# A change to a kernel

A Trainium2 kernel in Tile for eight cores. Each change is traced through the code before it is run; then its result is given, and at the end why.

## The inputs

From the reference program:

~~~python
kernel_name = 'mk_adaln_d1_jaxref_r8_046fdc'
~~~

The reference program's inputs, by name, type and shape, before any split over the cores:

~~~text
L0_attn_hidden_states: bfloat16 [2, 512, 512]
L0_attn_w_qa: bfloat16 [512, 192]
L0_attn_g_qa: bfloat16 [192]
L0_attn_w_qb: bfloat16 [192, 6144]
L0_attn_w_kva: bfloat16 [512, 128]
L0_attn_g_kva: bfloat16 [64]
L0_attn_w_kvb: bfloat16 [64, 8192]
L0_attn_w_o: bfloat16 [4096, 512]
L0_ffn_lora_A: bfloat16 [8, 16, 512]
L0_ffn_lora_B: bfloat16 [8, 512, 16]
L0_ffn_W: bfloat16 [512, 512]
L0_ffn_bias: bfloat16 [512]
L0_ffn_lora_weights: bfloat16 [8]
L0_c: bfloat16 [2, 512]
L0_wmod: bfloat16 [512, 3072]
~~~

## The kernel

This version passes the check below.

~~~python
import numpy as np
import ml_dtypes
import concourse.bass as bass
import concourse.tile as tile
from concourse import mybir
from concourse.libnrt import (
    TRN2_NUM_CORES_PER_NODE,
    PhysicalAddress,
    get_dma_mask_from_physical,
    logical_to_physical_core_id,
)
BF = mybir.dt.bfloat16
F32 = mybir.dt.float32
AF = mybir.ActivationFunctionType
ALU = mybir.AluOpType
NODE = TRN2_NUM_CORES_PER_NODE
QK = 192
LN_EPS = 1e-5
RMS_EPS = 1e-6
def input_shard_spec():
    heads = ("core_b", "hbm")
    return {
        "L0_attn_hidden_states": ("core_a", heads, None),
        "L0_attn_w_qb": (None, heads),
        "L0_attn_w_kvb": (None, heads),
        "L0_attn_w_o": (heads, None),
        "L0_c": ("core_a", None),
    }
def _rope_tables():
    inv = 1.0 / 10000.0 ** (np.arange(0, 64, 2, dtype=np.float32) / 64.0)
    freqs = np.outer(np.arange(512, dtype=np.float32), inv).astype(np.float32)
    emb = np.concatenate([freqs, freqs], -1)
    cos = np.cos(emb)
    sin = np.sin(emb)
    sin[:, :32] *= -1.0
    return cos, sin
def _q_tables():
    cos, sin = _rope_tables()
    c2 = np.concatenate([cos.T, cos.T], 0)
    s2 = np.concatenate([sin.T, sin.T], 0)
    return np.concatenate([c2, s2], 1).astype(ml_dtypes.bfloat16)
def _k_tables():
    cos, sin = _rope_tables()
    return np.concatenate([cos, sin], 1).astype(np.float32)
def _bits(mask):
    return [e for e in range(16) if mask >> e & 1]
def _spread(src, dsts, per):
    taken, out = 0, []
    for d in dsts:
        mine = [e for e in _bits(get_dma_mask_from_physical(src, d)) if not taken >> e & 1][:per]
        assert len(mine) == per
        m = sum(1 << e for e in mine)
        taken |= m
        out.append(m)
    return out
def _chip(arm):
    base = arm.logical - arm.logical % 8
    phys = [logical_to_physical_core_id(lg % NODE, arm.node_id_4 & 1, trn_type="TRN2")
            for lg in range(base, base + 8)]
    return arm.logical % 8, phys
def _send(arm, phys, to, mask, src, dst, sem):
    return bass.RemoteDMATransfer(
        dma_engine_mask=mask, srcs=[src],
        dsts=[bass.Dst(dst, rid=arm.pa.rid, pnc=PhysicalAddress.from_phys(phys[to]).pnc, write_sem=sem)],
        alu_op=bass.HOSTGEN_ALU_COPY)
def kernel(tc, ins, outs):
    from contextlib import ExitStack
    with ExitStack() as st:
        _kernel(st, tc, ins, outs)
def _kernel(st, tc, ins, outs):
    nc = tc.nc
    ET = mybir.EngineType
    x_d = ins["L0_attn_hidden_states"]
    c_d = ins["L0_c"]
    wmod_d = ins["L0_wmod"]
    wqa_d = ins["L0_attn_w_qa"]
    wkva_d = ins["L0_attn_w_kva"]
    gqa_d = ins["L0_attn_g_qa"]
    gkva_d = ins["L0_attn_g_kva"]
    wqb_d = ins["L0_attn_w_qb"]
    wkvb_d = ins["L0_attn_w_kvb"]
    wo_d = ins["L0_attn_w_o"]
    la_d = ins["L0_ffn_lora_A"]
    lb_d = ins["L0_ffn_lora_B"]
    fw_d = ins["L0_ffn_W"]
    fb_d = ins["L0_ffn_bias"]
    lw_d = ins["L0_ffn_lora_weights"]
    out_d = outs[0]
    qt_const = nc.inline_tensor(_q_tables(), name="qtab")
    kt_const = nc.inline_tensor(_k_tables(), name="ktab")
    sb = st.enter_context(tc.sbuf_pool(name="sb", bufs=1))
    psS = st.enter_context(tc.psum_pool(name="psS", bufs=2))
    psA = st.enter_context(tc.psum_pool(name="psA", bufs=2))
    psO = st.enter_context(tc.psum_pool(name="psO", bufs=2))
    def T(shape, dt, name):
        return sb.tile(shape, dt, name=name)
    def PS(dt=F32):
        return psS.tile([128, 1024 if dt == F32 else 2048], dt, name="ps_s", tag="s")
    def PA(dt=F32):
        return psA.tile([128, 512 if dt == F32 else 1024], dt, name="ps_a", tag="a")
    def PO(dt=F32):
        return psO.tile([128, 512 if dt == F32 else 1024], dt, name="ps_o", tag="o")
    x = T([128, 512], BF, "x")
    cT = T([128, 4], BF, "cT")
    wmC = T([128, 4, 512], BF, "wmC")
    wmS = T([128, 4, 512], BF, "wmS")
    wmG = T([128, 4, 512], BF, "wmG")
    wmB = T([128, 4, 1536], BF, "wmB")
    wqa = T([128, 4, 192], BF, "wqa")
    wkva = T([128, 4, 128], BF, "wkva")
    wqb = T([96, 2, 8, 192], BF, "wqb")
    wkvb = T([128, 4, 256], BF, "wkvb")
    wo = T([128, 8, 512], BF, "wo")
    qtab = T([128, 2, 512], BF, "qtab")
    ktab = T([128, 128], F32, "ktab")
    gq_b = T([128, 192], BF, "gq_b")
    gk_b = T([128, 64], BF, "gk_b")
    lA = T([128, 512], BF, "lA")
    lB = [T([128, 8, 16], BF, "lB%d" % i) for i in range(4)]
    fW = T([128, 4, 512], BF, "fW")
    coef = T([128, 1], BF, "coef")
    fb = T([1, 512], BF, "fb")
    snd = T([128, 584], BF, "snd")
    kv = T([128, 4, 584], BF, "kv")
    recv = [T([128, 4, 256], BF, "recv%d" % i) for i in range(2)]
    fin = [T([128, 8, 256], BF, "fin%d" % i) for i in range(2)]
    part = [T([128, 4, 2, 128], BF, "part%d" % i) for i in range(2)]
    res = [T([128, 256], BF, "res%d" % i) for i in range(2)]
    cc = st.enter_context(tc.collective(
        replica_groups=[list(range(8))],
        shared_outs=[kv[:], recv[0][:], recv[1][:], fin[0][:], fin[1][:]], sems=5))
    st.enter_context(tc.manual_schedule(engines={ET.PE, ET.Activation, ET.DVE, ET.Pool, ET.SP}))
    nc.scalar.preload_act_table_set("natural_log_exp_and_others")
    nc.scalar.dma_start(out=cT[:], in_=c_d[0, :].rearrange("(p j) -> p j", p=128))
    wm_v = wmod_d[:, :].rearrange("(p j) f -> p j f", p=128)
    nc.sync.dma_start(out=x[:], in_=x_d[0, :, :])
    nc.sync.dma_start(out=wmS[:], in_=wm_v[:, :, 0:512])
    nc.sync.dma_start(out=wmC[:], in_=wm_v[:, :, 512:1024])
    nc.sync.dma_start(out=wqa[:], in_=wqa_d[:, :].rearrange("(p j) f -> p j f", p=128))
    nc.sync.dma_start(out=wkva[:], in_=wkva_d[:, :].rearrange("(p j) f -> p j f", p=128))
    nc.sync.dma_start(out=wqb[:], in_=wqb_d[:, :].rearrange("(k p) (h c) -> p k h c", p=96, h=8))
    for e in range(2):
        nc.sync.dma_start(out=wkvb[64 * e:64 * e + 64, :, :],
                          in_=wkvb_d[:, :].rearrange("l (r e c) -> e l r c", r=4, e=2)[e])
    nc.sync.dma_start(out=qtab[:], in_=qt_const[:, :].rearrange("p (a t) -> p a t", a=2))
    ident_t = T([128, 128], BF, "ident")
    ident = ident_t[:]
    ones = T([128, 128], BF, "ones")
    nc.vector.memset(ones[:], 1.0)
    nc.gpsimd.affine_select(out=ident, in_=ones[:], pattern=[[-1, 128]], base=0, channel_multiplier=1,
                            compare_op=ALU.is_equal, fill=0.0)
    pid = nc.gpsimd.partition_id()
    nc.gpsimd.dma_start(out=ktab[:], in_=kt_const[bass.ds((pid % 4) * 128, 128), :])
    nc.gpsimd.dma_start(out=gq_b[:], in_=gqa_d[:].partition_broadcast(128))
    nc.gpsimd.dma_start(out=gk_b[:], in_=gkva_d[:].partition_broadcast(128))
    nc.gpsimd.dma_start(out=coef[:], in_=lw_d[:].unsqueeze(1).to_broadcast([8, 16]))
    eps = T([128, 2], F32, "eps")
    nc.vector.memset(eps[:, 0:1], LN_EPS)
    nc.vector.memset(eps[:, 1:2], 1e-18)
    nc.vector.memset(snd[:], 1.0)
    sig = T([128, 4], F32, "sig")
    siluT = T([128, 4], BF, "siluT")
    nc.scalar.activation(sig[:], cT[:], AF.Exp, scale=-1.0)
    nc.vector.tensor_scalar(sig[:], sig[:], 1.0, None, ALU.add)
    nc.vector.reciprocal(sig[:], sig[:])
    silf = T([128, 4], F32, "silf")
    sil2 = T([128, 4, 2], BF, "sil2")
    nc.vector.tensor_tensor(silf[:], cT[:], sig[:], ALU.mult)
    nc.vector.tensor_copy(siluT[:], silf[:])
    nc.vector.tensor_copy(sil2[:, :, 0], siluT[:])
    nc.vector.tensor_tensor(sil2[:, :, 1], silf[:], siluT[:], ALU.subtract)
    def h4(ap):
        return ap.rearrange("p (h q) -> p q h", q=4)
    def modcols(ps, n, w):
        for kc in range(4):
            for j in range(4):
                nc.tensor.matmul(ps[:, n + kc:n + kc + 1], lhsT=w(j, kc), rhs=siluT[:, j:j + 1],
                                 start=(j == 0), stop=(j == 3))
    def gatecols(ps, n, w):
        for kc in range(4):
            for j in range(4):
                nc.tensor.matmul(ps[:, n + 2 * kc:n + 2 * kc + 2], lhsT=w(j, kc), rhs=sil2[:, j, :],
                                 start=(j == 0), stop=(j == 3))
    def lnstats(src, tag):
        s6 = T([128, 6], F32, "s6" + tag)
        mv = T([128, 2], F32, "mv" + tag)
        rs = T([128, 1], F32, "rs" + tag)
        nc.vector.bn_stats(s6[:], src)
        nc.vector.bn_aggr(mv[:], s6[:])
        nc.scalar.activation(rs[:], mv[:, 1:2], AF.Ln, bias=eps[:, 0:1])
        nc.scalar.activation(rs[:], rs[:], AF.Exp, scale=-0.5)
        return mv, rs
    mv, rs = lnstats(x[:], "1")
    xn = T([128, 512], BF, "xn")
    xnT = T([128, 4, 128], BF, "xnT")
    hT = T([128, 4, 128], BF, "hT")
    nc.vector.tensor_scalar(xn[:], x[:], mv[:, 0:1], rs[:, 0:1], ALU.subtract, ALU.mult)
    xps = PO(BF)
    for j in range(4):
        nc.tensor.transpose(xps[:, j * 128:(j + 1) * 128], h4(xn[:])[:, j, :], ident)
    nc.scalar.copy(xnT[:], xps[:, 0:512].rearrange("p (j t) -> p j t", j=4))
    ms = PO()
    modcols(ms, 0, lambda j, kc: h4(wmS[:, j, :])[:, kc, :])
    sa = T([128, 4], F32, "sa")
    ca1 = T([128, 4], F32, "ca1")
    nc.vector.tensor_copy(sa[:], ms[:, 0:4])
    mc = PA()
    modcols(mc, 0, lambda j, kc: h4(wmC[:, j, :])[:, kc, :])
    nc.vector.tensor_scalar(ca1[:], mc[:, 0:4], 1.0, None, ALU.add)
    for j in range(4):
        nc.vector.tensor_scalar(hT[:, j, :], xnT[:, j, :], ca1[:, j:j + 1], sa[:, j:j + 1], ALU.mult, ALU.add)
    def warm(n):
        w = PA()
        for _ in range(n):
            nc.tensor.matmul(w[:], lhsT=ident, rhs=xn[:], start=True, stop=True)
    z = PS()
    for j in range(4):
        nc.tensor.matmul(z[:, 0:192], lhsT=hT[:, j, :], rhs=wqa[:, j, :], start=(j == 0), stop=(j == 3))
    for j in range(4):
        nc.tensor.matmul(z[:, 192:256], lhsT=hT[:, j, :], rhs=wkva[:, j, 0:64], start=(j == 0), stop=(j == 3))
    z2 = PA()
    for j in range(4):
        nc.tensor.matmul(z2[:, 0:64], lhsT=hT[:, j, :], rhs=wkva[:, j, 64:128], start=(j == 0), stop=(j == 3))
    zq, zk, zr = z[:, 0:192], z[:, 192:256], z2[:, 0:64]
    ssq = T([128, 2], F32, "ssq")
    junk = T([128, 256], BF, "junk")
    rinv = T([128, 2], F32, "rinv")
    kin = T([128, 192], BF, "kin")
    qc = T([128, 192], BF, "qc")
    kr1 = T([128, 64], F32, "kr1")
    kr2 = T([128, 64], F32, "kr2")
    nc.scalar.activation(junk[:, 0:192], zq, AF.Square, scale=192.0 ** -0.5, accum_out=ssq[:, 0:1])
    nc.scalar.activation(junk[:, 192:256], zk, AF.Square, scale=64.0 ** -0.5, accum_out=ssq[:, 1:2])
    nc.vector.tensor_tensor(kr1[:], zr, ktab[:, 0:64], ALU.mult)
    nc.vector.tensor_tensor(kr2[:, 0:32], zr[:, 32:64], ktab[:, 64:96], ALU.mult)
    nc.vector.tensor_tensor(kr2[:, 32:64], zr[:, 0:32], ktab[:, 96:128], ALU.mult)
    nc.vector.tensor_tensor(kin[:, 64:128], kr1[:], kr2[:], ALU.add)
    nc.scalar.activation(rinv[:], ssq[:], AF.Ln, bias=eps[:, 1:2])
    nc.scalar.activation(rinv[:], rinv[:], AF.Exp, scale=0.5)
    nc.vector.tensor_scalar(rinv[:], rinv[:], RMS_EPS, None, ALU.add)
    nc.vector.reciprocal(rinv[:], rinv[:])
    nc.vector.scalar_tensor_tensor(
        kin[:].rearrange("p (a c) -> p a c", a=3)[:, 0:3:2, :], zk.unsqueeze(1).to_broadcast([128, 2, 64]),
        rinv[:, 1:2], gk_b[:].unsqueeze(1).to_broadcast([128, 2, 64]), ALU.mult, ALU.mult)
    nc.vector.scalar_tensor_tensor(qc[:], zq, rinv[:, 0:1], gq_b[:], ALU.mult, ALU.mult)
    wqT = T([128, 8, 2, 96], BF, "wqT")
    wkT = T([128, 8, 64], BF, "wkT")
    wvT = T([128, 8, 64], BF, "wvT")
    WA = T([96, 2, 8, 64], BF, "WA")
    WR = T([96, 2, 8, 64], BF, "WR")
    WB = T([96, 2, 8, 64], BF, "WB")
    for k in range(2):
        nc.gpsimd.tensor_copy(WR[:, k, :, :], wqb[:, k, :, 128:192])
        nc.gpsimd.tensor_copy(WB[:, k, :, 0:32], wqb[:, k, :, 160:192])
        nc.gpsimd.tensor_copy(WB[:, k, :, 32:64], wqb[:, k, :, 128:160])
    nc.gpsimd.tensor_copy(snd[:, 512:576], kin[:, 0:64])
    def wq_half(half):
        ps = PS(BF)
        pv = ps[:, 0:768].rearrange("p (h k c) -> p h k c", h=4, k=2)
        for h in range(4):
            for k in range(2):
                nc.tensor.transpose(pv[:, h, k, :], wqb[:, k, 4 * half + h, 0:128], ident[0:96, 0:96])
        return pv
    pv0 = wq_half(0)
    warm(2)
    tk = PO(BF)
    for e in range(2):
        nc.tensor.transpose(tk[:, e * 128:e * 128 + 128], kin[:, 64 - 64 * e:192 - 64 * e], ident)
    tq = PO(BF)
    for k in range(2):
        nc.tensor.transpose(tq[0:96, k * 128:(k + 1) * 128], qc[:, k * 96:(k + 1) * 96], ident)
    nc.scalar.copy(snd[:, 256:512], tk[:, 0:256])
    nc.vector.tensor_copy(snd[0:96, 0:256], tq[0:96, 0:256])
    for arm in tc.SwitchCoreId([ET.Pool], n=4 * NODE):
        rank, phys = _chip(arm)
        b0 = rank - rank % 4
        masks = _spread(phys[rank], phys[b0:b0 + 4], 4)
        cc.remote_dma_fused([_send(arm, phys, b0 + j, masks[j], snd[:], kv[:, rank % 4, :], cc.sems[0].sem)
                             for j in range(4)])
    cc.wait_inc(cc.sems[0], 16, acquire=[kv[:]])
    nc.gpsimd.memset(wo[0:1, 0, 0:2], 0.0)
    nc.sync.dma_start(out=wo[:], in_=wo_d[:, :].rearrange("(h p) f -> p h f", p=128))
    nc.sync.dma_start(out=wmG[:], in_=wm_v[:, :, 1024:1536])
    nc.sync.dma_start(out=wmB[:], in_=wm_v[:, :, 1536:3072])
    nc.sync.dma_start(out=fb[:], in_=fb_d[:].unsqueeze(0))
    nc.sync.dma_start(out=fW[:], in_=fw_d[:, :].rearrange("(c p) f -> p c f", p=128))
    for oc in range(4):
        nc.sync.dma_start(out=lB[oc][:], in_=lb_d[:, oc * 128:(oc + 1) * 128, :].rearrange("n p r -> p n r"))
    nc.sync.dma_start(out=lA[:], in_=la_d[:, :, :].rearrange("n r f -> (n r) f"))
    nc.vector.tensor_copy(wqT[:, 0:4, :, :], pv0)
    warm(1)
    pv1 = wq_half(1)
    ps = PO(BF)
    for r in range(4):
        nc.tensor.transpose(ps[:, r * 128:(r + 1) * 128], wkvb[:, r, 0:128], ident)
    nc.scalar.copy(wqT[:, 4:8, :, :], pv1)
    nc.vector.tensor_copy(wkT[:], ps[:, 0:512].rearrange("p (h l) -> p h l", h=8))
    mps = PS()
    for k in range(2):
        for h in range(8):
            nc.tensor.matmul(mps[0:96, k * 512 + (h ^ 1) * 64:k * 512 + (h ^ 1) * 64 + 64],
                             lhsT=wqT[:, h, k, :], rhs=wkT[:, h, :], start=True, stop=True)
    for k, cp in ((0, nc.vector.tensor_copy), (1, nc.scalar.copy)):
        cp(WA[:, k, :, :], mps[0:96, k * 512:(k + 1) * 512].rearrange("p (h c) -> p h c", h=8))
    ps = PO(BF)
    for r in range(4):
        nc.tensor.transpose(ps[:, r * 128:(r + 1) * 128], wkvb[:, r, 128:256], ident)
    nc.vector.tensor_copy(wvT[:], ps[:, 0:512].rearrange("p (h l) -> p h l", h=8))
    warm(3)
    Q = T([128, 8, 512], BF, "Q")
    O = T([128, 4, 8, 64], BF, "O")
    OT = T([128, 4, 512], BF, "OT")
    L = T([128, 8, 4], F32, "L")
    Wvo = T([128, 4, 512], BF, "Wvo")
    ga = T([128, 4], F32, "ga")
    Ps = {}
    def qcT(k):
        return kv[0:96, :, k * 128:(k + 1) * 128]
    def KT(h, kt):
        return kv[:, kt, 256 + 128 * (h % 2):384 + 128 * (h % 2)]
    def qproj(r):
        t1 = sb.tile([128, 512], BF, name="t1", tag="t1", bufs=2)
        t2 = sb.tile([128, 512], BF, name="t2", tag="t2", bufs=2)
        a, rr, b = PA(), PA(), PO()
        for dst, w in ((rr, WR), (b, WB), (a, WA)):
            for k in range(2):
                nc.tensor.matmul(dst[:], lhsT=w[:, k, 2 * r:2 * r + 2, :].rearrange("p h c -> p (h c)"), rhs=qcT(k),
                                 start=(k == 0), stop=(k == 1))
        nc.vector.tensor_tensor(t1[:], rr[:], qtab[:, 0, :], ALU.mult)
        nc.vector.tensor_tensor(t2[:], b[:], qtab[:, 1, :], ALU.mult)
        nc.scalar.copy(Q[64:128, 2 * r, :], a[64:128, :])
        nc.scalar.copy(Q[0:64, 2 * r + 1, :], a[0:64, :])
        nc.vector.tensor_tensor(Q[0:64, 2 * r, :], t1[0:64, :], t2[0:64, :], ALU.add)
        nc.vector.tensor_tensor(Q[64:128, 2 * r + 1, :], t1[64:128, :], t2[64:128, :], ALU.add)
    def S(h, half):
        if half == 0:
            Ps[h] = sb.tile([128, 4, 512], BF, name="P", tag="P", bufs=3)
        s = PS()
        for i in range(2):
            kt = 2 * half + i
            nc.tensor.matmul(s[:, i * 512:(i + 1) * 512], lhsT=KT(h, kt), rhs=Q[:, h, :], start=True, stop=True)
        nc.scalar.activation(Ps[h][:, 2 * half:2 * half + 2, :], s[:].rearrange("p (k t) -> p k t", k=2),
                             AF.Exp, scale=QK ** -0.5)
    def PV(h):
        P = Ps.pop(h)
        o = PO()
        ov = o[:, 0:260].rearrange("p (q f) -> p q f", q=4)
        for qt in range(4):
            for kt in range(4):
                nc.tensor.matmul(ov[:, qt, :], lhsT=P[:, kt, qt * 128:(qt + 1) * 128],
                                 rhs=kv[:, kt, 512:577], start=(kt == 0), stop=(kt == 3))
        nc.vector.reciprocal(L[:, h, :], ov[:, :, 64])
        nc.vector.tensor_tensor(O[:, :, h, :], ov[:, :, 0:64],
                                L[:, h, :].unsqueeze(2).to_broadcast([128, 4, 64]), ALU.mult)
    def otrans(r):
        ps = PO(BF)
        for qt in range(4):
            nc.tensor.transpose(ps[:, qt * 128:(qt + 1) * 128],
                                O[:, qt, 2 * r:2 * r + 2, :].rearrange("p e l -> p (e l)"), ident)
        nc.vector.tensor_copy(OT[:, r, :], ps[:, 0:512])
    def wvo(r):
        ps = PO()
        for e in range(2):
            nc.tensor.matmul(ps[64 * e:64 * e + 64, :], lhsT=wvT[:, 2 * r + e, :], rhs=wo[:, 2 * r + e, :],
                             start=True, stop=True)
        nc.vector.tensor_copy(Wvo[:, r, :], ps[:])
    def gatecol(ps, dst, tag):
        src_t = T([128, 4], F32, "gs" + tag)
        src = src_t[:]
        nc.vector.tensor_reduce(src, ps.rearrange("p (k c) -> p k c", c=2), mybir.AxisListType.X, ALU.add)
        sg = T([128, 4], F32, "sg" + tag)
        mg = T([128, 4], F32, "mg" + tag)
        nc.vector.tensor_scalar(sg[:], src, 0.0, 0.5, ALU.is_ge, ALU.subtract)
        nc.scalar.activation(mg[:], src, AF.Abs, scale=2.0)
        nc.vector.scalar_tensor_tensor(dst, mg[:], 0.5, sg[:], ALU.max, ALU.mult)
    def acc(ps, hc, rs):
        for r in rs:
            nc.tensor.matmul(ps[:, 0:512], lhsT=h4(Wvo[:, r, :])[:, hc, :], rhs=OT[:, r, :],
                             start=(r == 0), stop=(r == 3))
    def evac(ps, hc):
        dst = part[hc // 2][:, :, hc % 2, :]
        src = ps[:, 0:512].rearrange("p (j t) -> p j t", j=4)
        if hc % 2 == 0:
            nc.scalar.mul(dst, src, ga[:, hc:hc + 1])
        else:
            nc.vector.tensor_scalar(dst, src, ga[:, hc:hc + 1], None, ALU.mult)
    cb1 = T([128, 4], F32, "cb1")
    gb = T([128, 4], F32, "gb")
    cs = T([128, 4, 2], BF, "cs")
    fbz = T([128, 4, 2], BF, "fbz")
    crow = T([2, 512], BF, "crow")
    rsum = T([2, 128], BF, "rsum")
    sel = T([2, 128], BF, "sel")
    zo = T([128, 2], BF, "zo")
    dg = T([128, 4, 128], BF, "dg")
    BT = T([128, 512], BF, "BT")
    W2u = T([128, 4, 512], BF, "W2u")
    W2 = T([128, 4, 512], BF, "W2")
    coef2 = T([128, 1], F32, "coef2")
    nc.gpsimd.memset(fbz[:], 0.0)
    nc.gpsimd.memset(sel[:], 0.0)
    nc.gpsimd.memset(sel[0:1, :], 1.0)
    nc.gpsimd.memset(zo[:, 0:1], 0.0)
    nc.gpsimd.memset(zo[:, 1:2], 1.0)
    def mod_ga():
        g = PO()
        gatecols(g, 0, lambda j, kc: h4(wmG[:, j, :])[:, kc, :])
        gatecol(g[:, 0:8], ga[:], "a")
    def mod_gb():
        g = PO()
        gatecols(g, 0, lambda j, kc: wmB[:, j, 1024 + kc * 128:1152 + kc * 128])
        gatecol(g[:, 0:8], gb[:], "b")
        for oc in range(4):
            nc.gpsimd.tensor_scalar(dg[:, oc, :], ident, gb[:, oc:oc + 1], None, ALU.mult)
    def mod_sb():
        m = PO()
        modcols(m, 0, lambda j, kc: h4(wmB[:, j, 0:512])[:, kc, :])
        for oc in range(4):
            nc.tensor.matmul(m[:, 4 + oc:5 + oc], lhsT=fb[0:1, oc * 128:(oc + 1) * 128], rhs=ones[0:1, 0:1],
                             start=True, stop=True)
        nc.vector.tensor_copy(cs[:, :, 0], m[:, 0:4])
        nc.vector.tensor_copy(fbz[:, :, 0], m[:, 4:8])
    def mod_cb():
        m = PO()
        modcols(m, 0, lambda j, kc: h4(wmB[:, j, 512:1024])[:, kc, :])
        nc.vector.tensor_scalar(cb1[:], m[:, 0:4], 1.0, None, ALU.add)
        nc.vector.tensor_scalar(cs[:, :, 1], cb1[:], -1.0 / 512, None, ALU.mult)
        nc.vector.tensor_scalar(coef2[:], coef[:], 2.0, None, ALU.mult)
    def w_bt():
        ps = PO()
        for oc in range(4):
            nc.tensor.matmul(ps[:, oc * 128:(oc + 1) * 128], lhsT=lB[oc][:].rearrange("p n r -> p (n r)"),
                             rhs=dg[:, oc, :], start=True, stop=True)
        nc.vector.tensor_scalar(BT[:], ps[:], coef2[:, 0:1], None, ALU.mult)
    def w_eff(kc):
        ps = PO()
        nc.tensor.matmul(ps[:], lhsT=h4(lA[:])[:, kc, :], rhs=BT[:], start=True, stop=False)
        for oc in range(4):
            nc.tensor.matmul(ps[:, oc * 128:(oc + 1) * 128], lhsT=h4(fW[:, oc, :])[:, kc, :],
                             rhs=dg[:, oc, :], start=False, stop=(oc == 3))
        (nc.scalar.copy if kc == 1 else nc.vector.tensor_copy)(W2u[:, kc, :], ps[:])
        nc.vector.tensor_scalar(W2[:, kc, :], W2u[:, kc, :], cb1[:, kc:kc + 1], None, ALU.mult)
    def w_rows():
        ps = PO()
        for kc in range(4):
            nc.tensor.matmul(ps[0:2, :], lhsT=cs[:, kc, :], rhs=W2u[:, kc, :], start=(kc == 0), stop=False)
        for oc in range(4):
            nc.tensor.matmul(ps[0:2, oc * 128:(oc + 1) * 128], lhsT=fbz[:, oc, :], rhs=dg[:, oc, :],
                             start=False, stop=(oc == 3))
        nc.vector.tensor_copy(crow[:], ps[0:2, :])
    qproj(0)
    qproj(1)
    S(0, 0)
    S(0, 1)
    qproj(2)
    S(1, 0)
    PV(0)
    S(1, 1)
    wvo(0)
    qproj(3)
    S(2, 0)
    PV(1)
    mod_ga()
    S(2, 1)
    wvo(1)
    otrans(0)
    S(3, 0)
    PV(2)
    mod_gb()
    S(3, 1)
    wvo(2)
    S(4, 0)
    PV(3)
    mod_sb()
    S(4, 1)
    wvo(3)
    otrans(1)
    S(5, 0)
    PV(4)
    mod_cb()
    S(5, 1)
    w_bt()
    S(6, 0)
    PV(5)
    S(6, 1)
    w_eff(0)
    otrans(2)
    S(7, 0)
    PV(6)
    S(7, 1)
    a01 = [PA(), PA()]
    for hc in range(2):
        acc(a01[hc], hc, range(3))
    a23 = [PS(), None]
    acc(a23[0], 2, range(3))
    PV(7)
    a23[1] = PS()
    acc(a23[1], 3, range(2))
    LO, HI = 1e-30, 1e30
    lc = T([128, 32], F32, "lc")
    bad = T([128, 32], BF, "bad")
    flag = T([1, 1], mybir.dt.int32, "flag")
    Lf = L[:].rearrange("p h q -> p (h q)")
    nc.vector.tensor_scalar(lc[:], Lf, LO, HI, ALU.max, ALU.min)
    nc.vector.tensor_tensor(bad[:], lc[:], Lf, ALU.not_equal)
    otrans(3)
    acc(a23[1], 3, [2])
    bps = PO()
    nc.tensor.matmul(bps[0:1, 0:32], lhsT=ones[:, 0:1], rhs=bad[:], start=True, stop=True)
    nc.vector.tensor_reduce(flag[:], bps[0:1, 0:32], mybir.AxisListType.X, ALU.max)
    for hc in range(4):
        acc((a01 + a23)[hc], hc, [3])
        evac((a01 + a23)[hc], hc)
    redo = nc.values_load(flag[0:1, 0:1], engines=[ET.PE, ET.Activation, ET.DVE, ET.Pool, ET.SP],
                          skip_runtime_bounds_check_because="only compared with zero")
    Pf = T([128, 512], BF, "Pf")
    PfT = T([128, 4, 128], BF, "PfT")
    nmx = T([128, 1], F32, "nmx")
    li = T([128, 1], F32, "li")
    with tc.If(redo != 0, preferred_fallthrough_block=False):
        with tc.For_i(0, 4, 1, hint_engines=()) as r:
            with tc.For_i(0, 4, 1, hint_engines=()) as qt:
                for e in range(2):
                    s = PO()
                    off = 256 + 128 * e
                    nc.tensor.matmul(s[:, 0:512],
                                     lhsT=Q[:].rearrange("p h t -> p (h t)")[:, bass.ds(r * 1024 + qt * 128 + e * 512, 128)],
                                     rhs=kv[:, :, off:off + 128], start=True, stop=True)
                    nc.vector.tensor_reduce(nmx[:], s[:, 0:512], mybir.AxisListType.X, ALU.max)
                    nc.vector.tensor_scalar(nmx[:], nmx[:], -QK ** -0.5, None, ALU.mult)
                    nc.scalar.activation(Pf[:], s[:, 0:512], AF.Exp, scale=QK ** -0.5, bias=nmx[:, 0:1])
                    tp = PO(BF)
                    for kt in range(4):
                        nc.tensor.transpose(tp[:, kt * 128:(kt + 1) * 128], Pf[:, kt * 128:(kt + 1) * 128], ident)
                    nc.vector.tensor_copy(PfT[:], tp[:, 0:512].rearrange("p (k q) -> p k q", k=4))
                    o = PO()
                    for kt in range(4):
                        nc.tensor.matmul(o[:, 0:65], lhsT=PfT[:, kt, :], rhs=kv[:, kt, 512:577],
                                         start=(kt == 0), stop=(kt == 3))
                    nc.vector.reciprocal(li[:], o[:, 64:65])
                    nc.vector.tensor_scalar(
                        O[:].rearrange("p q h l -> p (q h l)")[:, bass.ds(qt * 512 + r * 128 + e * 64, 64)],
                        o[:, 0:64], li[:, 0:1], None, ALU.mult)
        for r in range(4):
            otrans(r)
        for hc in range(4):
            p = PS()
            acc(p, hc, range(4))
            evac(p, hc)
    for arm in tc.SwitchCoreId([ET.Pool], n=4 * NODE):
        rank, phys = _chip(arm)
        b0 = rank - rank % 4
        masks = _spread(phys[rank], phys[b0:b0 + 4], 4)
        for half in range(2):
            cc.remote_dma_fused([_send(arm, phys, b0 + j, masks[j], part[half][:, j, :, :],
                                       recv[half][:, rank % 4, :], cc.sems[1 + half].sem)
                                 for j in range(4)])
    w_eff(1)
    w_eff(2)
    w_eff(3)
    w_rows()
    x2T = [T([128, 2, 128], BF, "x2T%d" % i) for i in range(2)]
    x2 = T([128, 512], F32, "x2")
    for half in range(2):
        xs = PA()
        for j in range(2):
            nc.tensor.matmul(xs[:, j * 128:(j + 1) * 128], lhsT=h4(x[:])[:, 2 * half + j, :], rhs=ident,
                             start=(j == 0), stop=False)
        cc.wait_inc(cc.sems[1 + half], 16, acquire=[recv[half][:]])
        for s in range(4):
            nc.tensor.matmul(xs[:, 0:256], lhsT=ident, rhs=recv[half][:, s, :], start=False, stop=(s == 3))
        cp = nc.scalar.copy if half == 0 else nc.vector.tensor_copy
        cp(x2T[half][:], xs[:, 0:256].rearrange("p (j t) -> p j t", j=2))
    x2r = PS()
    x2v = PO()
    y = PS()
    for j in range(4):
        nc.tensor.matmul(h4(x2r[:, 0:512])[:, j, :], lhsT=x2T[j // 2][:, j % 2, :], rhs=ident,
                         start=(j == 0), stop=(j == 3))
    rp = PA()
    for j in range(4):
        nc.tensor.matmul(rp[0:2, 0:128], lhsT=zo[:], rhs=x2T[j // 2][:, j % 2, :], start=(j == 0), stop=(j == 3))
    nc.scalar.copy(rsum[:], rp[0:2, 0:128])
    mv2, rs2 = lnstats(x2r[:, 0:512], "2")
    nc.tensor.matmul(x2v[:], lhsT=sel[:], rhs=crow[:], start=True, stop=False)
    for j in range(4):
        nc.tensor.matmul(h4(x2v[:])[:, j, :], lhsT=x2T[j // 2][:, j % 2, :], rhs=ident,
                         start=False, stop=(j == 3))
    nc.scalar.copy(x2[:], x2v[:])
    for half in range(2):
        yh = y[:, half * 512:half * 512 + 256]
        for j in range(4):
            nc.tensor.matmul(yh, lhsT=x2T[j // 2][:, j % 2, :],
                             rhs=W2[:, j, half * 256:(half + 1) * 256], start=(j == 0), stop=False)
        nc.tensor.matmul(yh, lhsT=rsum[:], rhs=crow[:, half * 256:(half + 1) * 256], start=False, stop=True)
    for half in range(2):
        nc.vector.scalar_tensor_tensor(res[half][:], y[:, half * 512:half * 512 + 256], rs2[:, 0:1],
                                       x2[:, half * 256:(half + 1) * 256], ALU.mult, ALU.add)
    for arm in tc.SwitchCoreId([ET.Pool, ET.SP], n=4 * NODE):
        rank, phys = _chip(arm)
        mask = get_dma_mask_from_physical(phys[rank], phys[0])
        mask = sum(1 << e for e in _bits(mask)[:8])
        for half in range(2):
            cc.remote_dma_fused([_send(arm, phys, 0, mask, res[half][:], fin[half][:, rank, :],
                                       cc.sems[3 + half].sem)])
        if rank == 0:
            for half in range(2):
                cc.wait_inc(cc.sems[3 + half], 64, acquire=[fin[half][:]])
                nc.sync.dma_start(
                    out=out_d[:, :, half * 256:(half + 1) * 256].rearrange("b (t p) f -> p (b t) f", p=128),
                    in_=fin[half][:])
~~~

## The check

Each version is built for the chip and then run in the instruction-level simulator with its race detector on. The run must end, and the outputs must be finite and agree with the reference within bounds. A version can fail by a data race, a semaphore race, a deadlock, NaN or inf, wrong values, a read of memory that it has not written, or a refusal by the build. The simulator fills memory that was never written with NaN and refuses most reads of bytes that still belong to an earlier tile. Tile gives a tile its slot at its first write; tiles of one tag take their slots in the order in which the code first writes them, while other ready work may be reordered; a deadlock over slots is found when the kernel is built.

## Change 1, to the kernel above

~~~diff
--- before.py
+++ after.py
@@ -120,15 +120,17 @@
     fW = T([128, 4, 512], BF, "fW")
     coef = T([128, 1], BF, "coef")
     fb = T([1, 512], BF, "fb")
-    snd = T([128, 584], BF, "snd")
-    kv = T([128, 4, 584], BF, "kv")
+    sndq = T([96, 256], BF, "sndq")
+    sndk = T([128, 328], BF, "sndk")
+    qv = T([96, 4, 256], BF, "qv")
+    kv = T([128, 4, 328], BF, "kv")
     recv = [T([128, 4, 256], BF, "recv%d" % i) for i in range(2)]
     fin = [T([128, 8, 256], BF, "fin%d" % i) for i in range(2)]
     part = [T([128, 4, 2, 128], BF, "part%d" % i) for i in range(2)]
     res = [T([128, 256], BF, "res%d" % i) for i in range(2)]
     cc = st.enter_context(tc.collective(
         replica_groups=[list(range(8))],
-        shared_outs=[kv[:], recv[0][:], recv[1][:], fin[0][:], fin[1][:]], sems=5))
+        shared_outs=[qv[:], kv[:], recv[0][:], recv[1][:], fin[0][:], fin[1][:]], sems=6))
     st.enter_context(tc.manual_schedule(engines={ET.PE, ET.Activation, ET.DVE, ET.Pool, ET.SP}))
     nc.scalar.preload_act_table_set("natural_log_exp_and_others")
     nc.scalar.dma_start(out=cT[:], in_=c_d[0, :].rearrange("(p j) -> p j", p=128))
@@ -157,7 +159,7 @@
     eps = T([128, 2], F32, "eps")
     nc.vector.memset(eps[:, 0:1], LN_EPS)
     nc.vector.memset(eps[:, 1:2], 1e-18)
-    nc.vector.memset(snd[:], 1.0)
+    nc.vector.memset(sndk[:], 1.0)
     sig = T([128, 4], F32, "sig")
     siluT = T([128, 4], BF, "siluT")
     nc.scalar.activation(sig[:], cT[:], AF.Exp, scale=-1.0)
@@ -190,37 +192,40 @@
         nc.scalar.activation(rs[:], mv[:, 1:2], AF.Ln, bias=eps[:, 0:1])
         nc.scalar.activation(rs[:], rs[:], AF.Exp, scale=-0.5)
         return mv, rs
+    ms = PO()
+    modcols(ms, 0, lambda j, kc: h4(wmS[:, j, :])[:, kc, :])
     mv, rs = lnstats(x[:], "1")
     xn = T([128, 512], BF, "xn")
     xnT = T([128, 4, 128], BF, "xnT")
     hT = T([128, 4, 128], BF, "hT")
+    sa = T([128, 4], F32, "sa")
+    ca1 = T([128, 4], F32, "ca1")
     nc.vector.tensor_scalar(xn[:], x[:], mv[:, 0:1], rs[:, 0:1], ALU.subtract, ALU.mult)
+    nc.vector.tensor_copy(sa[:], ms[:, 0:4])
     xps = PO(BF)
     for j in range(4):
         nc.tensor.transpose(xps[:, j * 128:(j + 1) * 128], h4(xn[:])[:, j, :], ident)
     nc.scalar.copy(xnT[:], xps[:, 0:512].rearrange("p (j t) -> p j t", j=4))
-    ms = PO()
-    modcols(ms, 0, lambda j, kc: h4(wmS[:, j, :])[:, kc, :])
-    sa = T([128, 4], F32, "sa")
-    ca1 = T([128, 4], F32, "ca1")
-    nc.vector.tensor_copy(sa[:], ms[:, 0:4])
     mc = PA()
     modcols(mc, 0, lambda j, kc: h4(wmC[:, j, :])[:, kc, :])
     nc.vector.tensor_scalar(ca1[:], mc[:, 0:4], 1.0, None, ALU.add)
     for j in range(4):
-        nc.vector.tensor_scalar(hT[:, j, :], xnT[:, j, :], ca1[:, j:j + 1], sa[:, j:j + 1], ALU.mult, ALU.add)
+        if j % 2 == 0:
+            nc.vector.tensor_scalar(hT[:, j, :], xnT[:, j, :], ca1[:, j:j + 1], sa[:, j:j + 1], ALU.mult, ALU.add)
+        else:
+            nc.scalar.activation(hT[:, j, :], xnT[:, j, :], AF.Identity, scale=ca1[:, j:j + 1], bias=sa[:, j:j + 1])
     def warm(n):
-        w = PA()
+        w = PO()
         for _ in range(n):
             nc.tensor.matmul(w[:], lhsT=ident, rhs=xn[:], start=True, stop=True)
-    z = PS()
+    z2 = PA()
+    z = PA()
+    for j in range(4):
+        nc.tensor.matmul(z2[:, 0:64], lhsT=hT[:, j, :], rhs=wkva[:, j, 64:128], start=(j == 0), stop=(j == 3))
     for j in range(4):
         nc.tensor.matmul(z[:, 0:192], lhsT=hT[:, j, :], rhs=wqa[:, j, :], start=(j == 0), stop=(j == 3))
     for j in range(4):
         nc.tensor.matmul(z[:, 192:256], lhsT=hT[:, j, :], rhs=wkva[:, j, 0:64], start=(j == 0), stop=(j == 3))
-    z2 = PA()
-    for j in range(4):
-        nc.tensor.matmul(z2[:, 0:64], lhsT=hT[:, j, :], rhs=wkva[:, j, 64:128], start=(j == 0), stop=(j == 3))
     zq, zk, zr = z[:, 0:192], z[:, 192:256], z2[:, 0:64]
     ssq = T([128, 2], F32, "ssq")
     junk = T([128, 256], BF, "junk")
@@ -229,6 +234,12 @@
     qc = T([128, 192], BF, "qc")
     kr1 = T([128, 64], F32, "kr1")
     kr2 = T([128, 64], F32, "kr2")
+    wqT = T([128, 8, 2, 96], BF, "wqT")
+    wkT = T([128, 8, 64], BF, "wkT")
+    wvT = T([128, 8, 64], BF, "wvT")
+    WA = T([96, 2, 8, 64], BF, "WA")
+    WR = T([96, 2, 8, 64], BF, "WR")
+    WB = T([96, 2, 8, 64], BF, "WB")
     nc.scalar.activation(junk[:, 0:192], zq, AF.Square, scale=192.0 ** -0.5, accum_out=ssq[:, 0:1])
     nc.scalar.activation(junk[:, 192:256], zk, AF.Square, scale=64.0 ** -0.5, accum_out=ssq[:, 1:2])
     nc.vector.tensor_tensor(kr1[:], zr, ktab[:, 0:64], ALU.mult)
@@ -239,45 +250,42 @@
     nc.scalar.activation(rinv[:], rinv[:], AF.Exp, scale=0.5)
     nc.vector.tensor_scalar(rinv[:], rinv[:], RMS_EPS, None, ALU.add)
     nc.vector.reciprocal(rinv[:], rinv[:])
+    nc.vector.scalar_tensor_tensor(qc[:], zq, rinv[:, 0:1], gq_b[:], ALU.mult, ALU.mult)
     nc.vector.scalar_tensor_tensor(
         kin[:].rearrange("p (a c) -> p a c", a=3)[:, 0:3:2, :], zk.unsqueeze(1).to_broadcast([128, 2, 64]),
         rinv[:, 1:2], gk_b[:].unsqueeze(1).to_broadcast([128, 2, 64]), ALU.mult, ALU.mult)
-    nc.vector.scalar_tensor_tensor(qc[:], zq, rinv[:, 0:1], gq_b[:], ALU.mult, ALU.mult)
-    wqT = T([128, 8, 2, 96], BF, "wqT")
-    wkT = T([128, 8, 64], BF, "wkT")
-    wvT = T([128, 8, 64], BF, "wvT")
-    WA = T([96, 2, 8, 64], BF, "WA")
-    WR = T([96, 2, 8, 64], BF, "WR")
-    WB = T([96, 2, 8, 64], BF, "WB")
     for k in range(2):
         nc.gpsimd.tensor_copy(WR[:, k, :, :], wqb[:, k, :, 128:192])
         nc.gpsimd.tensor_copy(WB[:, k, :, 0:32], wqb[:, k, :, 160:192])
         nc.gpsimd.tensor_copy(WB[:, k, :, 32:64], wqb[:, k, :, 128:160])
-    nc.gpsimd.tensor_copy(snd[:, 512:576], kin[:, 0:64])
-    def wq_half(half):
+    for half in range(2):
         ps = PS(BF)
         pv = ps[:, 0:768].rearrange("p (h k c) -> p h k c", h=4, k=2)
         for h in range(4):
             for k in range(2):
                 nc.tensor.transpose(pv[:, h, k, :], wqb[:, k, 4 * half + h, 0:128], ident[0:96, 0:96])
-        return pv
-    pv0 = wq_half(0)
-    warm(2)
+        nc.scalar.copy(wqT[:, 4 * half:4 * half + 4, :, :], pv)
+    ps = PA(BF)
+    for r in range(4):
+        nc.tensor.transpose(ps[:, r * 128:(r + 1) * 128], wkvb[:, r, 0:128], ident)
+    nc.scalar.copy(wkT[:], ps[:, 0:512].rearrange("p (h l) -> p h l", h=8))
+    tq = PO(BF)
+    for k in range(2):
+        nc.tensor.transpose(tq[0:96, k * 128:(k + 1) * 128], qc[:, k * 96:(k + 1) * 96], ident)
     tk = PO(BF)
     for e in range(2):
         nc.tensor.transpose(tk[:, e * 128:e * 128 + 128], kin[:, 64 - 64 * e:192 - 64 * e], ident)
-    tq = PO(BF)
-    for k in range(2):
-        nc.tensor.transpose(tq[0:96, k * 128:(k + 1) * 128], qc[:, k * 96:(k + 1) * 96], ident)
-    nc.scalar.copy(snd[:, 256:512], tk[:, 0:256])
-    nc.vector.tensor_copy(snd[0:96, 0:256], tq[0:96, 0:256])
+    nc.vector.tensor_copy(sndq[:], tq[0:96, 0:256])
+    nc.vector.tensor_copy(sndk[:, 0:256], tk[:, 0:256])
+    nc.gpsimd.tensor_copy(sndk[:, 256:320], kin[:, 0:64])
     for arm in tc.SwitchCoreId([ET.Pool], n=4 * NODE):
         rank, phys = _chip(arm)
         b0 = rank - rank % 4
         masks = _spread(phys[rank], phys[b0:b0 + 4], 4)
-        cc.remote_dma_fused([_send(arm, phys, b0 + j, masks[j], snd[:], kv[:, rank % 4, :], cc.sems[0].sem)
-                             for j in range(4)])
-    cc.wait_inc(cc.sems[0], 16, acquire=[kv[:]])
+        for s, d, sem in ((sndq, qv, 5), (sndk, kv, 0)):
+            cc.remote_dma_fused([_send(arm, phys, b0 + j, masks[j], s[:], d[:, rank % 4, :], cc.sems[sem].sem)
+                                 for j in range(4)])
+    cc.wait_inc(cc.sems[5], 16, acquire=[qv[:]])
     nc.gpsimd.memset(wo[0:1, 0, 0:2], 0.0)
     nc.sync.dma_start(out=wo[:], in_=wo_d[:, :].rearrange("(h p) f -> p h f", p=128))
     nc.sync.dma_start(out=wmG[:], in_=wm_v[:, :, 1024:1536])
@@ -287,14 +295,6 @@
     for oc in range(4):
         nc.sync.dma_start(out=lB[oc][:], in_=lb_d[:, oc * 128:(oc + 1) * 128, :].rearrange("n p r -> p n r"))
     nc.sync.dma_start(out=lA[:], in_=la_d[:, :, :].rearrange("n r f -> (n r) f"))
-    nc.vector.tensor_copy(wqT[:, 0:4, :, :], pv0)
-    warm(1)
-    pv1 = wq_half(1)
-    ps = PO(BF)
-    for r in range(4):
-        nc.tensor.transpose(ps[:, r * 128:(r + 1) * 128], wkvb[:, r, 0:128], ident)
-    nc.scalar.copy(wqT[:, 4:8, :, :], pv1)
-    nc.vector.tensor_copy(wkT[:], ps[:, 0:512].rearrange("p (h l) -> p h l", h=8))
     mps = PS()
     for k in range(2):
         for h in range(8):
@@ -302,11 +302,11 @@
                              lhsT=wqT[:, h, k, :], rhs=wkT[:, h, :], start=True, stop=True)
     for k, cp in ((0, nc.vector.tensor_copy), (1, nc.scalar.copy)):
         cp(WA[:, k, :, :], mps[0:96, k * 512:(k + 1) * 512].rearrange("p (h c) -> p h c", h=8))
-    ps = PO(BF)
+    ps = PA(BF)
     for r in range(4):
         nc.tensor.transpose(ps[:, r * 128:(r + 1) * 128], wkvb[:, r, 128:256], ident)
     nc.vector.tensor_copy(wvT[:], ps[:, 0:512].rearrange("p (h l) -> p h l", h=8))
-    warm(3)
+    warm(2)
     Q = T([128, 8, 512], BF, "Q")
     O = T([128, 4, 8, 64], BF, "O")
     OT = T([128, 4, 512], BF, "OT")
@@ -315,9 +315,9 @@
     ga = T([128, 4], F32, "ga")
     Ps = {}
     def qcT(k):
-        return kv[0:96, :, k * 128:(k + 1) * 128]
+        return qv[:, :, k * 128:(k + 1) * 128]
     def KT(h, kt):
-        return kv[:, kt, 256 + 128 * (h % 2):384 + 128 * (h % 2)]
+        return kv[:, kt, 128 * (h % 2):128 + 128 * (h % 2)]
     def qproj(r):
         t1 = sb.tile([128, 512], BF, name="t1", tag="t1", bufs=2)
         t2 = sb.tile([128, 512], BF, name="t2", tag="t2", bufs=2)
@@ -348,7 +348,7 @@
         for qt in range(4):
             for kt in range(4):
                 nc.tensor.matmul(ov[:, qt, :], lhsT=P[:, kt, qt * 128:(qt + 1) * 128],
-                                 rhs=kv[:, kt, 512:577], start=(kt == 0), stop=(kt == 3))
+                                 rhs=kv[:, kt, 256:321], start=(kt == 0), stop=(kt == 3))
         nc.vector.reciprocal(L[:, h, :], ov[:, :, 64])
         nc.vector.tensor_tensor(O[:, :, h, :], ov[:, :, 0:64],
                                 L[:, h, :].unsqueeze(2).to_broadcast([128, 4, 64]), ALU.mult)
@@ -432,13 +432,15 @@
             nc.tensor.matmul(ps[:, oc * 128:(oc + 1) * 128], lhsT=lB[oc][:].rearrange("p n r -> p (n r)"),
                              rhs=dg[:, oc, :], start=True, stop=True)
         nc.vector.tensor_scalar(BT[:], ps[:], coef2[:, 0:1], None, ALU.mult)
-    def w_eff(kc):
-        ps = PO()
+    def w_eff(kc, pool=PO):
+        ps = pool()
         nc.tensor.matmul(ps[:], lhsT=h4(lA[:])[:, kc, :], rhs=BT[:], start=True, stop=False)
         for oc in range(4):
             nc.tensor.matmul(ps[:, oc * 128:(oc + 1) * 128], lhsT=h4(fW[:, oc, :])[:, kc, :],
                              rhs=dg[:, oc, :], start=False, stop=(oc == 3))
-        (nc.scalar.copy if kc == 1 else nc.vector.tensor_copy)(W2u[:, kc, :], ps[:])
+        return ps
+    def w_eff_out(kc, ps):
+        (nc.scalar.copy if kc % 2 == 1 else nc.vector.tensor_copy)(W2u[:, kc, :], ps[:])
         nc.vector.tensor_scalar(W2[:, kc, :], W2u[:, kc, :], cb1[:, kc:kc + 1], None, ALU.mult)
     def w_rows():
         ps = PO()
@@ -450,6 +452,7 @@
         nc.vector.tensor_copy(crow[:], ps[0:2, :])
     qproj(0)
     qproj(1)
+    cc.wait_inc(cc.sems[0], 16, acquire=[kv[:]])
     S(0, 0)
     S(0, 1)
     qproj(2)
@@ -483,7 +486,7 @@
     S(6, 0)
     PV(5)
     S(6, 1)
-    w_eff(0)
+    w_eff_out(0, w_eff(0))
     otrans(2)
     S(7, 0)
     PV(6)
@@ -511,6 +514,8 @@
     for hc in range(4):
         acc((a01 + a23)[hc], hc, [3])
         evac((a01 + a23)[hc], hc)
+    w1 = w_eff(1)
+    w2 = w_eff(2, PA)
     redo = nc.values_load(flag[0:1, 0:1], engines=[ET.PE, ET.Activation, ET.DVE, ET.Pool, ET.SP],
                           skip_runtime_bounds_check_because="only compared with zero")
     Pf = T([128, 512], BF, "Pf")
@@ -522,7 +527,7 @@
             with tc.For_i(0, 4, 1, hint_engines=()) as qt:
                 for e in range(2):
                     s = PO()
-                    off = 256 + 128 * e
+                    off = 128 * e
                     nc.tensor.matmul(s[:, 0:512],
                                      lhsT=Q[:].rearrange("p h t -> p (h t)")[:, bass.ds(r * 1024 + qt * 128 + e * 512, 128)],
                                      rhs=kv[:, :, off:off + 128], start=True, stop=True)
@@ -535,7 +540,7 @@
                     nc.vector.tensor_copy(PfT[:], tp[:, 0:512].rearrange("p (k q) -> p k q", k=4))
                     o = PO()
                     for kt in range(4):
-                        nc.tensor.matmul(o[:, 0:65], lhsT=PfT[:, kt, :], rhs=kv[:, kt, 512:577],
+                        nc.tensor.matmul(o[:, 0:65], lhsT=PfT[:, kt, :], rhs=kv[:, kt, 256:321],
                                          start=(kt == 0), stop=(kt == 3))
                     nc.vector.reciprocal(li[:], o[:, 64:65])
                     nc.vector.tensor_scalar(
@@ -555,46 +560,52 @@
             cc.remote_dma_fused([_send(arm, phys, b0 + j, masks[j], part[half][:, j, :, :],
                                        recv[half][:, rank % 4, :], cc.sems[1 + half].sem)
                                  for j in range(4)])
-    w_eff(1)
-    w_eff(2)
-    w_eff(3)
+    w_eff_out(1, w1)
+    w_eff_out(2, w2)
+    w_eff_out(3, w_eff(3))
     w_rows()
     x2T = [T([128, 2, 128], BF, "x2T%d" % i) for i in range(2)]
     x2 = T([128, 512], F32, "x2")
+    s6 = T([128, 2, 6], F32, "s6b")
+    mv2 = T([128, 2], F32, "mv2")
+    rs2 = T([128, 1], F32, "rs2")
+    x2v = PO()
+    nc.tensor.matmul(x2v[:], lhsT=sel[:], rhs=crow[:], start=True, stop=False)
+    xs = [PA(), PA()]
     for half in range(2):
-        xs = PA()
         for j in range(2):
-            nc.tensor.matmul(xs[:, j * 128:(j + 1) * 128], lhsT=h4(x[:])[:, 2 * half + j, :], rhs=ident,
+            nc.tensor.matmul(xs[half][:, j * 128:(j + 1) * 128], lhsT=h4(x[:])[:, 2 * half + j, :], rhs=ident,
                              start=(j == 0), stop=False)
+    x2r = PS()
+    rp = PO()
+    for half in range(2):
         cc.wait_inc(cc.sems[1 + half], 16, acquire=[recv[half][:]])
         for s in range(4):
-            nc.tensor.matmul(xs[:, 0:256], lhsT=ident, rhs=recv[half][:, s, :], start=False, stop=(s == 3))
+            nc.tensor.matmul(xs[half][:, 0:256], lhsT=ident, rhs=recv[half][:, s, :], start=False, stop=(s == 3))
         cp = nc.scalar.copy if half == 0 else nc.vector.tensor_copy
-        cp(x2T[half][:], xs[:, 0:256].rearrange("p (j t) -> p j t", j=2))
-    x2r = PS()
-    x2v = PO()
-    y = PS()
-    for j in range(4):
-        nc.tensor.matmul(h4(x2r[:, 0:512])[:, j, :], lhsT=x2T[j // 2][:, j % 2, :], rhs=ident,
-                         start=(j == 0), stop=(j == 3))
-    rp = PA()
+        cp(x2T[half][:], xs[half][:, 0:256].rearrange("p (j t) -> p j t", j=2))
+    for half in range(2):
+        for j in range(2):
+            nc.tensor.matmul(x2r[:, half * 512 + j * 128:half * 512 + j * 128 + 128], lhsT=x2T[half][:, j, :],
+                             rhs=ident, start=(j == 0), stop=(j == 1))
+        nc.vector.bn_stats(s6[:, half, :], x2r[:, half * 512:half * 512 + 256])
     for j in range(4):
         nc.tensor.matmul(rp[0:2, 0:128], lhsT=zo[:], rhs=x2T[j // 2][:, j % 2, :], start=(j == 0), stop=(j == 3))
     nc.scalar.copy(rsum[:], rp[0:2, 0:128])
-    mv2, rs2 = lnstats(x2r[:, 0:512], "2")
-    nc.tensor.matmul(x2v[:], lhsT=sel[:], rhs=crow[:], start=True, stop=False)
+    nc.vector.bn_aggr(mv2[:], s6[:])
+    nc.scalar.activation(rs2[:], mv2[:, 1:2], AF.Ln, bias=eps[:, 0:1])
+    nc.scalar.activation(rs2[:], rs2[:], AF.Exp, scale=-0.5)
     for j in range(4):
         nc.tensor.matmul(h4(x2v[:])[:, j, :], lhsT=x2T[j // 2][:, j % 2, :], rhs=ident,
                          start=False, stop=(j == 3))
     nc.scalar.copy(x2[:], x2v[:])
     for half in range(2):
-        yh = y[:, half * 512:half * 512 + 256]
+        y = PA()
         for j in range(4):
-            nc.tensor.matmul(yh, lhsT=x2T[j // 2][:, j % 2, :],
+            nc.tensor.matmul(y[:, 0:256], lhsT=x2T[j // 2][:, j % 2, :],
                              rhs=W2[:, j, half * 256:(half + 1) * 256], start=(j == 0), stop=False)
-        nc.tensor.matmul(yh, lhsT=rsum[:], rhs=crow[:, half * 256:(half + 1) * 256], start=False, stop=True)
-    for half in range(2):
-        nc.vector.scalar_tensor_tensor(res[half][:], y[:, half * 512:half * 512 + 256], rs2[:, 0:1],
+        nc.tensor.matmul(y[:, 0:256], lhsT=rsum[:], rhs=crow[:, half * 256:(half + 1) * 256], start=False, stop=True)
+        nc.vector.scalar_tensor_tensor(res[half][:], y[:, 0:256], rs2[:, 0:1],
                                        x2[:, half * 256:(half + 1) * 256], ALU.mult, ALU.add)
     for arm in tc.SwitchCoreId([ET.Pool, ET.SP], n=4 * NODE):
         rank, phys = _chip(arm)
~~~

### Trace

1. Hunks in order.
- `snd` becomes `sndq` [96,256] and `sndk` [128,328]. `kv` becomes `qv` [96,4,256] and `kv` [128,4,328]. `qv` joins `shared_outs`, and sems go from 5 to 6.
- The memset moves to `sndk`.
- `ms` (tag o) moves ahead of `lnstats`, and `sa` is copied earlier.
- `hT` for odd j moves to ScalarE. `warm` takes tag o. `z2` then `z` both take tag a.
- The weight tiles are declared earlier, and `qc` is computed before `kin`.
- The copy of the first `wq` half, the second half and `wkT` move before the sends; `tq`, `tk` and their copies are reordered.
- Two fused sends use sems 5 and 0. The wait on sem 5 stays put; the wait on sem 0 moves after `qproj(1)`.
- `qcT` reads `qv`, and the offsets in `KT`, `PV` and the fallback change.
- `w_eff` is split. `w1` (tag o) and `w2` (tag a) are computed before the `If` and drained after it.
- In the tail, `x2v` is opened early, `xs` holds two tiles, `x2r` spans two banks, stats come in two chunks, `rp` moves to tag o, and `y` is one tag-a tile per half.

2. Who writes the send bytes? `sndq[:]` is filled whole by `tq[0:96, 0:256]`. `sndk` gets 1.0 everywhere, then `tk` in 0:256 and `kin[:, 0:64]` in 256:320. Column 320 keeps 1.0, and `kv[:, kt, 256:321]` reads 65 columns with the ones column last. `KT` reads 0:128 or 128:256, matching the e = 0 and e = 1 transposes. The fallback uses `off = 128 * e` and 256:321, consistent with this. Nothing unwritten is read.

3. Semaphore counts. Each arm sends to four cores with a four-engine mask per destination. Each core receives 4 senders x 4 engines = 16 on sem 5, and separately 16 on sem 0. The two fused sends share engines, so could `sndk` arrivals satisfy the `qv` wait? No: `((sndq, qv, 5), (sndk, kv, 0))` gives them separate counters. The indices 1–4 used elsewhere are untouched, and 5 fits `sems=6`.

4. Is `kv` read before its moved wait? `qproj(0)` and `qproj(1)` read `qcT`, now `qv`, acquired by `wait_inc(cc.sems[5]...)`. The first `kv` reader is `S(0, 0)`, one line below `wait_inc(cc.sems[0], 16, acquire=[kv[:]])`. The new sends have equal src and dst shapes: 96x256 and 128x328.

5. Early PSUM slots, in PE order. Tag o: `ms`, `xps`, `tq`, `tk`, `warm`. `ms` is freed by the `sa` copy, and `xps` by the `xnT` copy. Tag a: `mc`, `z2`, `z`, `ps` (wkT), `ps` (wvT). `z` needs `mc` freed, which the `ca1` instruction does; `hT` needs that instruction anyway. `ps` (wkT) needs `z2` or `z` freed. `kr1`/`kr2` free `z2` and need only earlier matmuls and the `ktab` load. The `z` readers need ScalarE's Square, Ln and Exp, which precede the `wqT` copies on that queue. There is no cycle. Tag s: two `wq` halves, then `mps`, which waits for a ScalarE copy that waits only on earlier transposes.

6. Bank and flag check for `z`. Columns 0:192 and 192:256 share a 2 KiB bank. The second group's `start` clears bits, but the first group has already issued its four matmuls, so nothing accumulates afterwards. The VectorE reads of `z2` sit in the other bank from `z`.

7. Is the odd-j activation legal? Scale and bias are [128,1] fp32 operands in SBUF, which the Trainium skill allows on an ACTIVATE, computing `func(scale * in + bias)`. It lists identity among the functions generated with a one-ULP budget, and cheap fillers such as copy and identity are in every set, so the preloaded set holds. `xnT*ca1 + sa` equals the VectorE form.

8. `w1` and `w2` live across the `If`. Does the fallback starve? Before it, tag o held `otrans(3)` and `bps`; both are read out by VectorE instructions earlier in the code. `w1` takes one slot and one remains. `s`, `tp` and `o` each need a slot: `s` is last read by the `Pf` activation, which `tp` needs anyway; `tp` is last read into `PfT`, which `o` needs. So one slot serves s, tp, o for e = 0, then e = 1, and each later iteration. The four `otrans` calls also pass through one slot, each ended by its copy. A strict alternation of slots would make `tp` wait for `w1`, drained only after the block; slots are taken from a pool of free ones, which leaves that cycle out. `p = PS()` is unaffected, and tag a is unused inside.

9. `w2 = w_eff(2, PA)` needs a slot of `a01`. Its readers, `evac` for hc 0 and 1, precede it in code and do not depend on it. Operands `BT`, `dg`, `lA` and `fW` were used by `w_eff(0)` already. Each group starts with a full 512-column `start=True`, then adds.

10. Tail slots. Tag o: `w_eff(3)`, `w_rows`, `x2v`, `rp`. The first two are drained by the `W2u` and `crow` copies, and `x2v` needs `crow` regardless. `rp` takes the other slot while `x2v` stays open. Tag a: `xs[0]`, `xs[1]`, `y`, `y`. `xs` needs `w2` drained, by `w_eff_out(2, w2)`, a VectorE copy. Each `y` follows an `x2T` copy that frees an `xs`. No queue waits on its own later work.

11. Open accumulations. `xs[0]` and `xs[1]` occupy separate banks, so `start=(j == 0)` in one does not clear the other. In each, j = 1 overwrites clear bits and the `recv` matmuls then add. `x2v` is opened over all 512 columns and stays alone in its bank until the strided adds. `x2r` half 0 covers bank 0 and half 1 covers bank 1, so `bn_stats` on half 0 does not touch the bank PE writes for half 1.

12. Statistics. `s6` is [128,2,6], with two equal chunks of 256 columns. Column order within a chunk differs from before, but mean and variance ignore order. `bn_aggr` over the [2,6] chunk layout combines equal counts; its shape check is not visible. `mv2`, `rs2`, `rsum` and `x2` are all written before the instructions that read them. ScalarE order (`rsum`, Ln, Exp, `x2`) waits only on earlier PE and VectorE work.

13. SBUF totals: `qv` + `kv` use 2048 + 2624 = 4672 bytes, as before; `sndq` + `sndk` use 512 + 656 = 1168, also as before. Growth elsewhere is a few dozen bytes.

14. Weighing. No certain fault was found. The riskiest new access is `w1` held across the fallback's tag-o tiles; the remaining free slot and the `Pf` and `PfT` reads close it. The split of the sends is closed by separate semaphores and the wait before `S(0, 0)`. The forecast is a pass, with a build-time slot deadlock as the leading alternative.

Verdict before the run: it passes the check (chance of passing: 77 in 100).

### Result

The version deadlocked.

~~~text
concourse.bass_interp.DeadlockException: Deadlock detected!
Tile ps_o_1922 (needed by I-1907, BassTileConditionalBlock from kernel.py::525) is waiting for a slot of tag 'o' of pool 'psO' (bufs=2); only 1 of that tag's slots is held (by ps_o_1884), but this control-flow block can't start until as many are free as its body uses.
If the tiles on a line above must be live at the same time, raise bufs= for their tag or give some of them another tag.
Core 0, ins I-2006, BassTileSwitchBlock from kernel.py::555 deadlocked waiting for instruction I-1999, InstActivation from kernel.py::384 to complete in instruction I-2006
Core 0, ins I-2006, BassTileSwitchBlock from kernel.py::555 deadlocked waiting for instruction I-1993, InstTensorScalarPtr from kernel.py::386 to complete in instruction I-2006
Core 0, ins I-2006, BassTileSwitchBlock from kernel.py::555 deadlocked waiting for instruction I-2005, InstTensorScalarPtr from kernel.py::386 to complete in instruction I-2006
Core 0, ins I-2006, BassTileSwitchBlock from kernel.py::555 deadlocked waiting for instruction I-1987, InstActivation from kernel.py::384 to complete in instruction I-2006
Core 0, ins I-2006, BassTileSwitchBlock from kernel.py::555 deadlocked waiting for instruction I-1907, BassTileConditionalBlock from kernel.py::525 to start in instruction I-2006
Core 0, ins I-3031, InstTensorCopy from kernel.py::443 deadlocked waiting for instruction I-1907, BassTileConditionalBlock from kernel.py::525 to start in instruction I-3031
Core 0, ins I-3032, InstTensorScalarPtr from kernel.py::444 deadlocked waiting for instruction I-3031, InstTensorCopy from kernel.py::443 to complete in instruction I-3032
Core 0, ins I-3032, InstTensorScalarPtr from kernel.py::444 deadlocked waiting for instruction I-1907, BassTileConditionalBlock from kernel.py::525 to start in instruction I-3032
[cut]
~~~

## Trying a fix

The message says that the conditional block I-1907 needs ps_o_1922 of tag 'o' in psO (bufs=2). One slot is held, by ps_o_1884, and the block cannot start until as many are free as its body uses. The body's `s`, `tp` and `o` come from `PO()`, so it wants both slots. The holder is most likely `w1`: `w1 = w_eff(1)` takes the default `PO` before the block, and `w_eff_out(1, w1)` frees it after the block. The Switch block I-2006, the copy I-3031 and I-3032 also wait for I-1907 to start; the rest is cut. Step 8 counted one free slot as enough. This repair leaves tag o free across the block. Tag a is unused there and has two slots, which also fit `w2`, so the early matmuls keep their place.

~~~diff
--- before.py
+++ after.py
@@ -515,5 +515,5 @@
         acc((a01 + a23)[hc], hc, [3])
         evac((a01 + a23)[hc], hc)
-    w1 = w_eff(1)
+    w1 = w_eff(1, PA)
     w2 = w_eff(2, PA)
     redo = nc.values_load(flag[0:1, 0:1], engines=[ET.PE, ET.Activation, ET.DVE, ET.Pool, ET.SP],
~~~

Before the block, `w1` and `w2` take the slots of `a01[0]` and `a01[1]`, which the first two `evac` calls free without needing either tile. Tag o is then empty when the block starts. After it, `w_eff_out` for 1 and 2 drains both tag-a slots before `xs` is written. What remains is a fault that the build stop hid: a value or race in the split sends, or in the chunked `bn_aggr`. Neither shows in the code, so a pass is likely. Chance of passing: 86 in 100.

The patched version passed the check.

The run confirms that with `w1` in tag a the block can start and the check passes; the patched version was not run on a chip. The patch cures the fault for the check and keeps the early matmuls. It gives up the slack in tag a: both slots stay held across the block, and `w1` now waits for an `evac`. No other printed place needs mending. Hunks such as the chunked `bn_aggr` passed only together.

## Why change 1 failed

The deciding rule comes from the message: a control-flow block whose body opens all its tiles of a tag itself, as here, starts only when as many slots of that tag are free as its body uses, however its tiles could follow one another. Before the change, `w_eff(1)` opened and drained its tile behind the block. No tag-o tile stayed live across it, so both slots could be free at entry.

On a chip. The build stops while the instructions are being ordered, so no program exists and nothing reaches a chip.

The trace in hindsight. Step 8 reached the right place and closed it wrongly. It said "`w1` takes one slot and one remains" and "So one slot serves s, tp, o", tracing the body as if its tiles were allocated one at a time in straight-line code. The unchecked assumption was that this block may start with fewer free slots than its body uses. Slots do come from a pool of free ones, but that does not support "which leaves that cycle out": the one slot left free was fewer than the block needs at entry. Step 10's "No queue waits on its own later work" was false as well: its tag-o list leaves out `w1`, and the block waits for the copy of `w1` that stands behind the block.

The printed code showed the pattern: a tag-o tile opened before `with tc.If(redo != 0` and last read after it, while the body calls `PO()` itself. The `w2 = w_eff(2, PA)` on the next line uses a tag that the body does not touch.

Step 14 named that same hold as the riskiest access, wrongly took it as closed by "the remaining free slot", and ranked a slot deadlock only as the alternative. Step 9's need for a slot of `a01` stands, and the patched version, which takes both of them, passed.

To carry over. When a change keeps a pool tile live across a Tile control-flow block, such as this `If`, check whether the body allocates from the same tag: when the body opens all its tiles of that tag itself, as here, the block starts only when as many slots are free as its body uses, so a sequence that would fit through one slot inside the body does not help.
